# A change to a kernel

A Trainium2 kernel in raw Bass. Each change is traced through the code before it is run; then its result is given, and at the end why.

## The inputs

From the reference program:

~~~python
kernel_name = 'mk_adj_resnorm_d1_adj_r2_cd0312'
_drawn_inputs = setup_inputs
def setup_inputs(seed: int=0):
    np.random.seed(seed)
    _w = jnp.asarray
    def _rec_inputs():
        import jax
        import jax.numpy as jnp
        _gk = jax.random.key(seed)
        x = -0.000929 + 1 * jax.random.normal(jax.random.fold_in(_gk, 1), (2048, 256), jnp.float32)
        _a = jax.random.bernoulli(jax.random.fold_in(_gk, 2), 0.00390625, (2048, 2048))
        _af = _a.astype(jnp.float32)
        _af = _af * jax.random.uniform(jax.random.fold_in(_gk, 3), (2048, 2048), jnp.float32, 0.05, 5.22011)
        adj = _af
        return (x, adj)
    x, adj = _rec_inputs()
    def _L0_gnn_setup():
        import jax, jax.numpy as jnp
        import numpy as np
        N = 1024
        HID = 256
        H = 8
        key = jax.random.key(seed)
        ks = jax.random.split(key, 8)
        x = jax.random.normal(ks[0], (N, HID), dtype=jnp.float32)
        sp = jax.random.normal(ks[1], (N, N), dtype=jnp.float32)
        zero_mask = jax.random.uniform(ks[2], (N, N)) < 0.2
        spatial_encoding = jnp.where(zero_mask, 0.0, sp)
        edge_encoding = jax.random.normal(ks[3], (N, N), dtype=jnp.float32)
        s = 1.0 / np.sqrt(HID)
        Wq = jax.random.normal(ks[4], (HID, HID * H), dtype=jnp.float32) * s
        Wk = jax.random.normal(ks[5], (HID, HID * H), dtype=jnp.float32) * s
        Wv = jax.random.normal(ks[6], (HID, HID * H), dtype=jnp.float32) * s
        Wout = jax.random.normal(ks[7], (HID * H, HID), dtype=jnp.float32) * (1.0 / np.sqrt(HID * H))
        return {'x': x, 'spatial_encoding': spatial_encoding, 'edge_encoding': edge_encoding, 'Wq': Wq, 'Wk': Wk, 'Wv': Wv, 'Wout': Wout}
    _L0_gnn_all = _L0_gnn_setup()
    _L0_gnn_in = {k: v for k, v in _L0_gnn_all.items() if k in ('Wq', 'Wk', 'Wv', 'Wout')}
    del _L0_gnn_all
    return {'x': x, 'adj': adj, 'L0_gnn_Wq': _L0_gnn_in['Wq'], 'L0_gnn_Wk': _L0_gnn_in['Wk'], 'L0_gnn_Wv': _L0_gnn_in['Wv'], 'L0_gnn_Wout': _L0_gnn_in['Wout']}
def setup_inputs(seed=0):
    import zlib
    import numpy as np
    out = dict(_drawn_inputs(seed))
    spreads = {}
    factors = {}
    for name, (base, spread) in spreads.items():
        noise = np.random.default_rng([zlib.crc32(name.encode()), seed]).standard_normal(out[name].shape)
        drawn = base * np.exp(spread * noise) if base else spread * noise
        out[name] = jnp.asarray(drawn.astype(out[name].dtype))
    for name, factor in factors.items():
        out[name] = (out[name] * factor).astype(out[name].dtype)
    return out
~~~

## The kernel

This version passes the check below.

~~~python
from contextlib import ExitStack
import concourse.bass as bass
from concourse import mybir
F32 = mybir.dt.float32
F32R = mybir.dt.float32r
U8 = mybir.dt.uint8
ALU = mybir.AluOpType
ACT = mybir.ActivationFunctionType
AX_X = mybir.AxisListType.X
P = 128
BANK = 512
HI, LO = 0, 1
BIG = 2.0 ** 100
FLOOR = -1.0e6
NO_FLOOR = -(2.0 ** 120)
LOWEST = -3.0e38
EPS = 1e-5
QUAD, QUADS = 32, 4
LAG = 3
RING = 6
SLOTS = 5
def graph_attention_layernorm(nc, x, adj, wq, wk, wv, wout, out):
    N, D = x.shape
    H = wq.shape[1] // D
    C = N // (N // H)
    R = N // H
    KC = D // P
    HALVES = R // P
    TILES = C * HALVES
    BANKS = N // BANK
    TPB = BANK // P
    CHUNKS = N // P
    ALL = H * TILES
    SCALE = float(D) ** -0.5
    assert C == H and KC == 2 and HALVES == 2 and BANKS == 4 and BANK == KC * R and TILES == 16
    with ExitStack() as ctx:
        def sem(name):
            return ctx.enter_context(nc.semaphore(name))
        def sbuf(name, shape, dt=F32, where=ctx):
            return where.enter_context(nc.sbuf_tensor(name, shape, dt))
        m_dram = nc.dram_tensor("m_dram", [TILES, P, N], F32, kind="Internal").ap()
        y_acc = sbuf("y_acc", [P, TILES, D])
        ident = sbuf("ident", [P, P])
        k_split = sbuf("k_split", [P, 2, KC, N], F32R)
        v_split = sbuf("v_split", [P, CHUNKS, 2, D], F32R)
        q_split = [sbuf(f"q_split{i}", [P, 2, KC, R], F32R) for i in range(2)]
        vt_split = [sbuf(f"vt_split{i}", [P, 2, KC, R], F32R) for i in range(2)]
        before = ExitStack()
        raw_places = []
        for i in range(SLOTS + 1):
            sbuf(f"high_place{i}", [P, KC, D], where=before)
            raw_places.append(sbuf(f"raw_w{i}", [P, KC, D], where=before))
        sbuf("high_place_x", [P, HALVES, D], where=before)
        raw_x = sbuf("raw_x", [P, HALVES, D], where=before)
        raw_slot, raw_wout = raw_places[:SLOTS], raw_places[SLOTS]
        before.close()
        w_slot = [sbuf(f"w_slot{i}", [P, 2, KC, D], F32R) for i in range(SLOTS)]
        w_out = sbuf("w_out", [P, 2, KC, D], F32R)
        x_t = sbuf("x_t", [P, 2, KC, R], F32R)
        m_sb = [sbuf(f"m_sb{i}", [P, N]) for i in range(2)]
        t_p = sbuf("t_p", [P, N])
        blocks = [sbuf(f"blocks{i}", [P, N]) for i in range(2)]
        p_turned = sbuf("p_turned", [P, N])
        p_split = [sbuf(f"p_split{i}", [P, 2, N], F32R) for i in range(2)]
        adj_place = [blocks[1][:, i * BANK:(i + 1) * BANK] for i in range(BANKS)]
        def turned_place(tau):
            return blocks[0 if tau <= TILES else tau % 2]
        def turned_before(tau):
            return tau - 1 if tau <= TILES else tau - 2 if tau > TILES + 1 else None
        by_pool, by_dve = {}, {}
        for a in range(TILES * BANKS):
            t, q = divmod(a, BANKS)
            kind = by_pool if q in ((2,) if t == 0 else (0, 1, 2)) else by_dve
            kind[a] = len(kind) + 1
        zero_mark = [sbuf(f"zero_mark{i}", [P, BANK], U8) for i in range(3)]
        small = sbuf("small", [P, 180])
        taken = [0]
        def part_of_small(n):
            taken[0] += n
            return small[:, taken[0] - n:taken[0]]
        maxima = part_of_small(TILES * (BANKS + 1)).rearrange("p (t b) -> p t b", t=TILES)
        neg_max, row_sum, floor_exp, rdenom, count, no_mask = (part_of_small(TILES) for _ in range(6))
        chunk_count = part_of_small(BANKS)
        ln = sbuf("ln", [P, 144])
        bn = ln[:, 0:6]
        mean_var = ln[:, 8:8 + 2 * TILES].rearrange("p (t s) -> p t s", s=2)
        var_eps, std, rstd, newton, inv = (ln[:, 64 + i * TILES:64 + (i + 1) * TILES] for i in range(5))
        y_bank = [ctx.enter_context(nc.psum_tensor(f"y_bank{i}", [P, BANK], F32)) for i in range(2)]
        bank = [ctx.enter_context(nc.psum_tensor(f"bank{i}", [P, BANK], F32)) for i in range(RING)]
        ident_filled, ident_ready = sem("ident_filled"), sem("ident_ready")
        x_loaded = sem("x_loaded")
        w_loaded = [sem(f"w_loaded{i}") for i in range(SLOTS)]
        w_hi, w_lo = sem("w_hi"), sem("w_lo")
        wout_loaded, wout_hi, wout_lo = sem("wout_loaded"), sem("wout_hi"), sem("wout_lo")
        y_early, y_late = sem("y_early"), sem("y_late")
        projected, proj_hi = sem("projected"), sem("proj_hi")
        scores_done = sem("scores_done")
        emptied = [sem(f"emptied{i}") for i in range(RING)]
        max_ready, exp_done, floor_done = sem("max_ready"), sem("exp_done"), sem("floor_done")
        turned = sem("turned")
        shuffled = [sem(f"shuffled{i}") for i in range(QUADS)]
        p_hi, p_lo = sem("p_hi"), sem("p_lo")
        denom_ready, rdenom_ready = sem("denom_ready"), sem("rdenom_ready")
        y_done, y_half, y_added = sem("y_done"), sem("y_half"), sem("y_added")
        adj_loaded = [sem(f"adj_loaded{i}") for i in range(4)]
        marked, m_scaled, m_by_pool, m_by_dve = sem("marked"), sem("m_scaled"), sem("m_by_pool"), sem("m_by_dve")
        counted, floor_part, floors = sem("counted"), sem("floor_part"), sem("floors")
        m_stored = sem("m_stored")
        m_loaded = [sem(f"m_loaded{i}") for i in range(2)]
        bn_ready, mv_ready, ln_var, ln_std = sem("bn_ready"), sem("mv_ready"), sem("ln_var"), sem("ln_std")
        ln_step, normed, stored = sem("ln_step"), sem("normed"), sem("stored")
        adj_rows = adj.rearrange("(f p c) j -> c f p j", f=HALVES, c=C)
        x_tokens = x.rearrange("(f p c) e -> f p c e", f=HALVES, c=C)
        out_tokens = out.rearrange("(f p c) e -> f p c e", f=HALVES, c=C)
        y_tokens = y_acc[:].rearrange("p (c f) e -> p f c e", f=HALVES)
        TERMS = [(a, b, k) for k in range(KC) for a, b in ((HI, HI), (HI, LO), (LO, HI))]
        home, nth, fills = {}, {}, [0] * RING
        def give_home(key):
            r = len(home) % RING
            fills[r] += 1
            home[key] = (r, fills[r])
            if key[0] != "s":
                nth[key] = len(nth)
        w_order = {}
        def in_order(key):
            give_home(key)
            if key[0] in ("k", "q", "vt"):
                w_order[key] = len(w_order)
        LAST_Q = 2 * (C - 2)
        TURN_X = LAST_Q + 1
        FIRST_V = {(0, 3): (("vt", 0), ("vt", 1)), (1, 0): (("v", 0), ("vt", 2)), (1, 1): (("v", 1), ("vt", 3)),
                   (1, 2): (("v", 2), ("vt", 4)), (1, 3): (("v", 3), ("vt", 5)), (2, 0): (("v", 4), ("vt", 6)),
                   (2, 1): (("v", 5), ("vt", 7)), (2, 2): (("v", 6),), (2, 3): (("v", 7),)}
        LATER_V = {(1, 3): (("vt", 0),), (2, 0): (("vt", 1),), (2, 1): (("v", 0), ("vt", 2), ("v", 1), ("vt", 3)),
                   (2, 2): (("v", 2), ("vt", 4)), (2, 3): (("v", 3), ("vt", 5)), (3, 0): (("v", 4), ("vt", 6)),
                   (3, 1): (("v", 5), ("vt", 7)), (3, 2): (("v", 6), ("v", 7))}
        FIRST_K = {(0, 0): (4, 5), (0, 1): (6, 7)}
        NEXT_K = {(TILES - 1, 0): (0,), (TILES - 1, 1): (1, 2), (TILES - 1, 2): (3, 4), (TILES - 1, 3): (5, 6)}
        def due(tau, b):
            h, t = divmod(tau, TILES)
            if h >= H:
                return
            for c in FIRST_K.get((t, b), ()) if h == 0 else ((C - 1,) if (t, b) == (0, 0) else ()):
                yield "k", h, c
            if t % 2 == 0 and t <= LAST_Q and b == (2 if tau == 0 else 1):
                yield "q", h, t // 2 + 1
            for kind, c in (LATER_V if h else FIRST_V).get((t, b), ()):
                yield kind, h, c
            if h + 1 < H:
                if (t, b) == (TURN_X, 1):
                    yield "x", h + 1
                if (t, b) == (TILES - 2, 2):
                    yield "q", h + 1, 0
                for c in NEXT_K.get((t, b), ()):
                    yield "k", h + 1, c
        START = (("k", 0, 0), ("k", 0, 1), ("q", 0, 0), ("k", 0, 2), ("k", 0, 3))
        in_order(("x", 0))
        for key in START:
            in_order(key)
        w_by = {}
        for tau in range(ALL):
            for b in range(BANKS):
                in_order(("s", tau, b))
                for key in due(tau, b):
                    in_order(key)
                w_by[tau, b] = len(w_order)
        w_keys = list(w_order)
        Y_LATE = TILES // 2
        EARLY_NORM = TILES - 3
        NORM_PARTS = [slice(0, EARLY_NORM), slice(EARLY_NORM, TILES - 1), slice(TILES - 1, TILES)]
        EARLY_OUT = EARLY_NORM // 2 * 2
        def q_slot(h, c):
            return q_split[(h * C + c) % 2]
        def halves(bank_ap):
            return bank_ap[:].rearrange("p (o r) -> p o r", o=2)
        def place_of(key, part):
            kind, h = key[0], key[1]
            if kind == "x":
                return x_t[:, part]
            if kind == "k":
                return k_split[:, part, :, key[2] * R:(key[2] + 1) * R]
            if kind == "q":
                return q_slot(h, key[2])[:, part]
            if kind == "vt":
                return vt_split[key[2] % 2][:, part]
            return v_split[:, key[2] * HALVES:(key[2] + 1) * HALVES, part, :]
        def w_of(key):
            return w_slot[w_order[key] % SLOTS]
        def rows_of(w, h):
            return w[h * R:(h + 1) * R, :].rearrange("(a p) e -> p a e", p=P)
        def quad(i):
            return slice(i * QUAD, (i + 1) * QUAD)
        def m_piece(a):
            t, q = divmod(a, BANKS)
            rows = BANK // C
            return m_sb[t % 2][:].rearrange("p (c r) -> p c r", c=C)[:, :, q * rows:(q + 1) * rows]
        def by_chunk(ap):
            return ap.rearrange("p (j i b) -> p j i b", i=QUADS, b=QUAD)
        with nc.Block() as block:
            @block.sync
            def _(sp):
                src = {"k": wk, "q": wq, "vt": wv}
                def load_x(h):
                    if h:
                        sp.wait_ge(projected, nth["q", h - 1, C - 1] + 1)
                    sp.dma_start(raw_x[:], rows_of(x, h)).then_inc(x_loaded, 16)
                loaded = [0]
                def load_w(upto):
                    while loaded[0] < min(upto, len(w_keys)):
                        n = loaded[0]
                        loaded[0] = n + 1
                        key = w_keys[n]
                        if n >= SLOTS:
                            sp.wait_ge(projected, nth[w_keys[n - SLOTS]] + 1)
                        columns = src[key[0]].rearrange("(k p) n -> p k n", p=P)[:, :, key[2] * D:(key[2] + 1) * D]
                        sp.dma_start(raw_slot[n % SLOTS][:], columns).then_inc(w_loaded[n % SLOTS], 16)
                def load_wout(h):
                    if h:
                        sp.wait_ge(projected, nth["v", h - 1, C - 1] + 1)
                    sp.dma_start(raw_wout[:], rows_of(wout, h)).then_inc(wout_loaded, 16)
                def m_of(a):
                    if a in by_pool:
                        sp.wait_ge(m_by_pool, by_pool[a])
                    else:
                        sp.wait_ge(m_by_dve, by_dve[a])
                def load_adj(t, q):
                    if t >= TILES:
                        return
                    if t:
                        m_of((t - 1) * BANKS + q)
                    sp.dma_start(adj_place[q], adj_rows[t // 2, t % 2][:, q * BANK:(q + 1) * BANK]
                                 ).then_inc(adj_loaded[q], 16)
                def store_m(t):
                    m_of(t * BANKS + 2)
                    m_of(t * BANKS + 3)
                    if t:
                        sp.wait_ge(m_stored, 16 * t)
                    sp.dma_start(m_dram[t], m_sb[t % 2][:]).then_inc(m_stored, 16)
                def load_y(c_first, c_stop, loaded_sem):
                    for f in range(HALVES):
                        sp.dma_start(y_tokens[:, f, c_first:c_stop], x_tokens[f][:, c_first:c_stop]
                                     ).then_inc(loaded_sem, 16)
                def shuffle(tau, i):
                    if i == 0:
                        sp.wait_ge(turned, tau + 1)
                    if tau:
                        sp.wait_ge(p_lo, 4 * (tau - 1) + i + 1)
                    for j in range(QUADS - 1):
                        sp.dma_start(p_turned[quad(j), i * BANK:(i + 1) * BANK],
                                     turned_place(tau)[quad(i), j * BANK:(j + 1) * BANK]).then_inc(shuffled[i], 16)
                load_x(0)
                load_w(2)
                load_adj(0, 0)
                load_w(4)
                load_adj(0, 1)
                load_w(5)
                load_adj(0, 2)
                load_adj(0, 3)
                load_w(SLOTS + 2)
                for q in range(BANKS):
                    load_adj(1, q)
                load_w(SLOTS + len(START))
                load_wout(0)
                for tau in range(ALL + 1):
                    h, t = divmod(tau, TILES)
                    if h == 0:
                        store_m(t)
                    if tau == 2:
                        load_y(0, Y_LATE // 2, y_early)
                    if tau == 6:
                        load_y(Y_LATE // 2, C, y_late)
                    for i in range(QUADS):
                        if tau < ALL:
                            load_w(w_by[tau, i] + SLOTS)
                        if tau:
                            shuffle(tau - 1, i)
                        if i == 1 and t == LAST_Q and h + 1 < H:
                            load_x(h + 1)
                    if h == 0:
                        for q in range(BANKS):
                            load_adj(t + 2, q)
                    if t == 5 and h + 1 < H:
                        load_wout(h + 1)
                assert loaded[0] == len(w_keys)
                def store_out(first, stop):
                    for f in range(HALVES):
                        sp.dma_start(out_tokens[f][:, first:stop], y_tokens[:, f, first:stop]).then_inc(stored, 16)
                sp.wait_ge(normed, 8)
                store_out(0, 4)
                sp.wait_ge(normed, EARLY_NORM)
                store_out(4, EARLY_OUT // 2)
                for t in range(EARLY_OUT, TILES):
                    sp.wait_ge(normed, t + 1)
                    sp.dma_start(out_tokens[t % 2][:, t // 2], y_tokens[:, t % 2, t // 2]).then_inc(stored, 16)
                sp.wait_ge(stored, 16 * (2 * HALVES + TILES - EARLY_OUT))
            @block.tensor
            def _(pe):
                def own(key):
                    r, fill = home[key]
                    if fill > 1:
                        pe.wait_ge(emptied[r], fill - 1)
                    return bank[r]
                def wait_emptied(key):
                    r, fill = home[key]
                    pe.wait_ge(emptied[r], fill)
                def project(key, left, right):
                    dst = own(key)
                    for o in range(2):
                        for i, (a, b, k) in enumerate(TERMS):
                            mm = nc.tensor.matmul(dst[:, o * R:(o + 1) * R], left[:, a, k, o * P:(o + 1) * P],
                                                  right[:, b, k, :], start=(i == 0), stop=(i == len(TERMS) - 1))
                    mm.then_inc(projected, 1)
                def project_x(key):
                    wait_emptied(("x", key[1]))
                    pe.wait_ge(w_lo, w_order[key] + 1)
                    project(key, w_of(key), x_t)
                def project_v(key):
                    kind, h, c = key
                    pe.wait_ge(wout_lo, h + 1)
                    wait_emptied(("vt", h, c))
                    project(key, vt_split[c % 2], w_out)
                def turn_x(h):
                    dst = own(("x", h))
                    pe.wait_ge(x_loaded, 16 * (h + 1))
                    for kc in range(KC):
                        for f in range(HALVES):
                            mm = nc.tensor.transpose(dst[:, kc * R + f * P:kc * R + (f + 1) * P],
                                                     raw_x[:, f, kc * P:(kc + 1) * P], ident[:])
                    mm.then_inc(projected, 1)
                def scores(tau, b):
                    h, t = divmod(tau, TILES)
                    f = t % 2
                    dst = own(("s", tau, b))
                    q = q_slot(h, t // 2)
                    if b == 0 and f == 0:
                        wait_emptied(("q", h, t // 2))
                    if t == 0:
                        wait_emptied(("k", h, 2 * b))
                        wait_emptied(("k", h, 2 * b + 1))
                    for i, (a, kk, k) in enumerate(TERMS):
                        mm = nc.tensor.matmul(dst[:], q[:, a, k, f * P:(f + 1) * P],
                                              k_split[:, kk, k, b * BANK:(b + 1) * BANK],
                                              start=(i == 0), stop=(i == len(TERMS) - 1))
                    mm.then_inc(scores_done, 1)
                def values(tau, g):
                    h, t = divmod(tau, TILES)
                    y = y_bank[tau % 2]
                    if g == 0:
                        pe.wait_ge(p_lo, 4 * (tau + 1))
                        if tau >= 2:
                            pe.wait_ge(y_added, tau - 1)
                    if t == 0:
                        wait_emptied(("v", h, 2 * g))
                        wait_emptied(("v", h, 2 * g + 1))
                    for j in range(TPB * g, TPB * (g + 1)):
                        hi, lo = (p_split[tau % 2][:, part, j * P:(j + 1) * P] for part in (HI, LO))
                        first, last = j == 0, j == CHUNKS - 1
                        if first:
                            nc.tensor.matmul(y[:], hi, v_split[:, j].rearrange("p s d -> p (s d)"),
                                             start=True, stop=False)
                        nc.tensor.matmul(y[:, 0:D], lo, v_split[:, j, HI], start=False, stop=False)
                        if not first:
                            mm = nc.tensor.matmul(y[:], hi, v_split[:, j].rearrange("p s d -> p (s d)"),
                                                  start=False, stop=last)
                    if g == BANKS - 1:
                        mm.then_inc(y_done, 1)
                pe.wait_ge(ident_ready, 1)
                turn_x(0)
                for key in START:
                    project_x(key)
                for tau in range(ALL + LAG):
                    for g in range(BANKS):
                        if tau < ALL:
                            scores(tau, g)
                        for key in due(tau, g):
                            if key[0] == "x":
                                turn_x(key[1])
                            elif key[0] == "v":
                                project_v(key)
                            else:
                                project_x(key)
                        if tau >= LAG:
                            values(tau - LAG, g)
            @block.gpsimd
            def _(pool):
                nc.gpsimd.memset(t_p[:, 0:P], 1.0).then_inc(ident_filled, 1)
                pool.wait_ge(ident_filled, 1)
                nc.gpsimd.affine_select(out=ident[:], in_=t_p[:, 0:P], compare_op=ALU.is_equal, fill=0.0, base=0,
                                        pattern=[[-1, P]], channel_multiplier=1).then_inc(ident_ready, 1)
                split = [0]
                def lo_w(upto):
                    while split[0] < min(upto, len(w_keys)):
                        n = split[0]
                        split[0] = n + 1
                        w = w_slot[n % SLOTS]
                        pool.wait_ge(w_hi, n + 1)
                        nc.gpsimd.tensor_tensor(w[:, LO], raw_slot[n % SLOTS][:], w[:, HI].bitcast(F32),
                                                ALU.subtract).then_inc(w_lo, 1)
                def lo_wout(h):
                    pool.wait_ge(wout_hi, h + 1)
                    nc.gpsimd.tensor_tensor(w_out[:, LO], raw_wout[:], w_out[:, HI].bitcast(F32),
                                            ALU.subtract).then_inc(wout_lo, 1)
                def lo_p(tau, i):
                    hi, lo = (by_chunk(p_split[tau % 2][:, part])[:, :, i, :] for part in (HI, LO))
                    pool.wait_ge(p_hi, 4 * tau + i + 1)
                    nc.gpsimd.tensor_tensor(lo, p_turned[:, i * BANK:(i + 1) * BANK].rearrange(
                        "p (j b) -> p j b", b=QUAD), hi.bitcast(F32), ALU.subtract).then_inc(p_lo, 1)
                def add_adj(t, q):
                    a = t * BANKS + q
                    pool.wait_ge(m_scaled, by_pool[a])
                    nc.gpsimd.tensor_tensor(m_piece(a), m_piece(a), adj_place[q].rearrange("p (r c) -> p c r", c=C),
                                            ALU.add).then_inc(m_by_pool, 1)
                lo_w(3)
                for key in START:
                    lo_w(w_order[key] + 4)
                    if key == START[2]:
                        add_adj(0, 2)
                for tau in range(ALL + LAG):
                    t = tau % TILES
                    for b in range(BANKS):
                        if 2 <= tau < ALL + 2 and b < 2:
                            lo_p(tau - 2, 2 * b)
                            lo_p(tau - 2, 2 * b + 1)
                        if tau + 1 < TILES and b:
                            add_adj(t + 1, b - 1)
                        for key in due(tau, b):
                            if key in w_order:
                                lo_w(w_order[key] + 3)
                    if t == 0 and tau < ALL:
                        lo_wout(tau // TILES)
            @block.scalar
            def _(act):
                split = [0]
                def hi_w(upto):
                    while split[0] < min(upto, len(w_keys)):
                        n = split[0]
                        split[0] = n + 1
                        w = w_slot[n % SLOTS]
                        act.wait_ge(w_loaded[n % SLOTS], 16 * (n // SLOTS + 1))
                        nc.scalar.activation(w[:, HI], raw_slot[n % SLOTS][:], ACT.Copy).then_inc(w_hi, 1)
                def hi_wout(h):
                    act.wait_ge(wout_loaded, 16 * (h + 1))
                    nc.scalar.activation(w_out[:, HI], raw_wout[:], ACT.Copy).then_inc(wout_hi, 1)
                def hi_of(key):
                    act.wait_ge(projected, nth[key] + 1)
                    nc.scalar.activation(place_of(key, HI), halves(bank[home[key][0]]), ACT.Copy,
                                         scale=SCALE / 2 if key[0] == "q" else 1.0).then_inc(proj_hi, 1)
                def exp_tile(tau):
                    t = tau % TILES
                    act.wait_ge(max_ready, tau + 1)
                    nc.scalar.activation(t_p[:], t_p[:], ACT.Exp, bias=neg_max[:, t:t + 1], scale=1.0,
                                         accum_out=row_sum[:, t:t + 1]).then_inc(exp_done, 1)
                    nc.scalar.activation(floor_exp[:, t:t + 1], maxima[:, t, BANKS:BANKS + 1], ACT.Exp,
                                         bias=neg_max[:, t:t + 1], scale=1.0).then_inc(floor_done, 1)
                def hi_p(tau, i):
                    if i == 0 and tau >= 2:
                        act.wait_ge(y_done, tau - 1)
                    act.wait_ge(shuffled[i], 64 * (tau + 1))
                    nc.scalar.activation(by_chunk(p_split[tau % 2][:, HI])[:, :, i, :],
                                         p_turned[:, i * BANK:(i + 1) * BANK].rearrange("p (j b) -> p j b", b=QUAD),
                                         ACT.Copy).then_inc(p_hi, 1)
                def sqrt_of(part, tiles):
                    act.wait_ge(ln_var, part + 1)
                    nc.scalar.activation(std[:, tiles], var_eps[:, tiles], ACT.Sqrt).then_inc(ln_std, 1)
                def load_m(tau):
                    if tau == TILES:
                        act.wait_ge(m_stored, 16 * TILES)
                    act.dma_start(m_sb[tau % 2][:], m_dram[tau % TILES]).then_inc(m_loaded[tau % 2], 16)
                def scale_mark(t, q):
                    a = t * BANKS + q
                    if t >= 2:
                        act.wait_ge(m_stored, 16 * (t - 1))
                        act.wait_ge(max_ready, t - 1)
                    act.wait_ge(marked, a + 1)
                    nc.scalar.activation(m_piece(a), zero_mark[q % 2][:].rearrange("p (r c) -> p c r", c=C), ACT.Copy,
                                         scale=-BIG).then_inc(m_scaled, 1)
                def shuffle(tau, i):
                    if i == 0:
                        act.wait_ge(turned, tau + 1)
                    if tau:
                        act.wait_ge(p_lo, 4 * (tau - 1) + i + 1)
                    j = QUADS - 1
                    act.dma_start(p_turned[quad(j), i * BANK:(i + 1) * BANK],
                                  turned_place(tau)[quad(i), j * BANK:(j + 1) * BANK]).then_inc(shuffled[i], 16)
                hi_w(1)
                hi_of(("x", 0))
                hi_w(3)
                for key in START:
                    hi_of(key)
                    hi_w(w_order[key] + 4)
                    if key == START[2]:
                        scale_mark(0, 2)
                for tau in range(ALL + LAG):
                    h, t = divmod(tau, TILES)
                    if 1 <= tau <= ALL:
                        exp_tile(tau - 1)
                    if TILES <= tau + 1 < ALL:
                        load_m(tau + 1)
                    for b in range(BANKS):
                        if 2 <= tau < ALL + 2 and b < 2:
                            hi_p(tau - 2, 2 * b)
                            hi_p(tau - 2, 2 * b + 1)
                        if tau + 1 < TILES and b < 3:
                            scale_mark(t + 1, b)
                        for key in due(tau, b):
                            hi_of(key)
                            if key in w_order:
                                hi_w(w_order[key] + 3)
                        if 1 <= tau <= ALL and b == 2:
                            for i in range(QUADS):
                                shuffle(tau - 1, i)
                    if t == 0 and tau < ALL:
                        hi_wout(h)
                    if tau == ALL:
                        sqrt_of(0, NORM_PARTS[0])
                sqrt_of(1, NORM_PARTS[1])
                sqrt_of(2, NORM_PARTS[2])
            @block.vector
            def _(dve):
                def lo_of(key):
                    r = home[key][0]
                    dve.wait_ge(proj_hi, nth[key] + 1)
                    hi = place_of(key, HI).bitcast(F32)
                    if key[0] == "q":
                        nc.vector.scalar_tensor_tensor(out=place_of(key, LO), in0=halves(bank[r]), scalar=SCALE / 2,
                                                       in1=hi, op0=ALU.mult, op1=ALU.subtract
                                                       ).then_inc(emptied[r], 1)
                    else:
                        nc.vector.tensor_tensor(place_of(key, LO), halves(bank[r]), hi, ALU.subtract
                                                ).then_inc(emptied[r], 1)
                def score(tau, b):
                    r, t = home["s", tau, b][0], tau % TILES
                    dve.wait_ge(scores_done, BANKS * tau + b + 1)
                    if b == 0 and tau >= TILES:
                        dve.wait_ge(m_loaded[tau % 2], 16 * (tau // 2 - TILES // 2 + 1))
                    if b == 0 and tau:
                        dve.wait_ge(turned, tau)
                    if tau < TILES and b == 0:
                        dve.wait_ge(m_by_pool, by_pool[tau * BANKS + 2])
                        dve.wait_ge(m_by_dve, by_dve[tau * BANKS + 3])
                    nc.vector.tensor_tensor_reduce(out=t_p[:, b * BANK:(b + 1) * BANK], in0=bank[r][:],
                                                   in1=m_sb[tau % 2][:, b * BANK:(b + 1) * BANK], scale=2.0,
                                                   scalar=LOWEST, op0=ALU.add, op1=ALU.max,
                                                   accum_out=maxima[:, t, b:b + 1]).then_inc(emptied[r], 1)
                def row_max(tau):
                    t = tau % TILES
                    for b in range(BANKS):
                        r, fill = home["s", tau, b]
                        dve.wait_ge(emptied[r], fill)
                    if tau < TILES:
                        dve.wait_ge(floors, tau + 1)
                    nc.vector.tensor_reduce(neg_max[:, t:t + 1], maxima[:, t], AX_X, ALU.max,
                                            negate=True).then_inc(max_ready, 1)
                def turn(tau):
                    if tau and turned_before(tau) is not None:
                        for i in range(QUADS):
                            dve.wait_ge(shuffled[i], 64 * (turned_before(tau) + 1))
                    elif tau:
                        dve.wait_ge(m_by_pool, len(by_pool))
                        dve.wait_ge(m_by_dve, len(by_dve))
                    dve.wait_ge(exp_done, tau + 1)
                    nc.vector.transpose(turned_place(tau)[:].rearrange("p (q j b) -> p j q b", q=QUADS, b=QUAD),
                                        t_p[:].rearrange("p (j q b) -> p j q b", q=QUADS, b=QUAD)
                                        ).then_inc(turned, 1)
                def denominator(tau):
                    t = tau % TILES
                    dve.wait_ge(floor_done, tau + 1)
                    nc.vector.scalar_tensor_tensor(out=row_sum[:, t:t + 1], in0=floor_exp[:, t:t + 1],
                                                   scalar=count[:, t:t + 1], in1=row_sum[:, t:t + 1],
                                                   op0=ALU.mult, op1=ALU.add).then_inc(denom_ready, 1)
                    dve.wait_ge(denom_ready, tau + 1)
                    nc.vector.reciprocal(rdenom[:, t:t + 1], row_sum[:, t:t + 1]).then_inc(rdenom_ready, 1)
                def add_y(tau):
                    t = tau % TILES
                    y = y_acc[:, t, :]
                    if tau == 0:
                        dve.wait_ge(y_early, 32)
                    if tau == Y_LATE:
                        dve.wait_ge(y_late, 32)
                    dve.wait_ge(rdenom_ready, tau + 1)
                    dve.wait_ge(y_done, tau + 1)
                    nc.vector.scalar_tensor_tensor(out=y, in0=y_bank[tau % 2][:, 0:D], scalar=rdenom[:, t:t + 1], in1=y,
                                                   op0=ALU.mult, op1=ALU.add).then_inc(y_half, 1)
                    dve.wait_ge(y_half, tau + 1)
                    nc.vector.scalar_tensor_tensor(out=y, in0=y_bank[tau % 2][:, D:2 * D], scalar=rdenom[:, t:t + 1],
                                                   in1=y, op0=ALU.mult, op1=ALU.add).then_inc(y_added, 1)
                def build(t, q):
                    a = t * BANKS + q
                    mark = zero_mark[q % 2 if a in by_pool else 2]
                    dve.wait_ge(adj_loaded[q], 16 * (t + 1))
                    if t:
                        dve.wait_ge(counted, t)
                    if a in by_pool and by_pool[a] > 2:
                        dve.wait_ge(m_scaled, by_pool[a] - 1)
                    if a in by_dve and by_dve[a] > 1:
                        dve.wait_ge(m_by_dve, by_dve[a] - 1)
                    nc.vector.tensor_scalar(mark[:], adj_place[q], 0.0, None, ALU.is_equal, ALU.add,
                                            accum_out=chunk_count[:, q:q + 1]).then_inc(marked, 1)
                    if a in by_dve:
                        if t >= 2:
                            dve.wait_ge(m_stored, 16 * (t - 1))
                        dve.wait_ge(marked, a + 1)
                        nc.vector.scalar_tensor_tensor(
                            out=m_piece(a), in0=mark[:].rearrange("p (r c) -> p c r", c=C), scalar=-BIG,
                            in1=adj_place[q].rearrange("p (r c) -> p c r", c=C),
                            op0=ALU.mult, op1=ALU.add).then_inc(m_by_dve, 1)
                    if q == BANKS - 1:
                        nc.vector.tensor_reduce(count[:, t:t + 1], chunk_count, AX_X, ALU.add).then_inc(counted, 1)
                        dve.wait_ge(counted, t + 1)
                        nc.vector.tensor_scalar(no_mask[:, t:t + 1], count[:, t:t + 1], 0.0, NO_FLOOR,
                                                ALU.is_equal, ALU.mult).then_inc(floor_part, 1)
                        dve.wait_ge(floor_part, t + 1)
                        nc.vector.tensor_scalar(maxima[:, t, BANKS:BANKS + 1], no_mask[:, t:t + 1], FLOOR, None,
                                                ALU.add).then_inc(floors, 1)
                def moments(t):
                    dve.wait_ge(y_added, (H - 1) * TILES + t + 1)
                    if t:
                        dve.wait_ge(mv_ready, t)
                    nc.vector.bn_stats(bn, y_acc[:, t, :]).then_inc(bn_ready, 1)
                    dve.wait_ge(bn_ready, t + 1)
                    nc.vector.bn_aggr(mean_var[:, t, :], bn).then_inc(mv_ready, 1)
                def all_vars(part, tiles):
                    dve.wait_ge(mv_ready, tiles.stop)
                    nc.vector.tensor_scalar(var_eps[:, tiles], mean_var[:, tiles, 1], EPS, None,
                                            ALU.add).then_inc(ln_var, 1)
                def inverse_std(part, tiles):
                    dve.wait_ge(ln_std, part + 1)
                    nc.vector.reciprocal(rstd[:, tiles], std[:, tiles]).then_inc(ln_step, 1)
                    dve.wait_ge(ln_step, 5 * part + 1)
                    nc.vector.tensor_tensor(newton[:, tiles], rstd[:, tiles], rstd[:, tiles],
                                            ALU.mult).then_inc(ln_step, 1)
                    dve.wait_ge(ln_step, 5 * part + 2)
                    nc.vector.tensor_tensor(inv[:, tiles], newton[:, tiles], var_eps[:, tiles],
                                            ALU.mult).then_inc(ln_step, 1)
                    dve.wait_ge(ln_step, 5 * part + 3)
                    nc.vector.tensor_scalar(newton[:, tiles], inv[:, tiles], -0.5, 1.5, ALU.mult,
                                            ALU.add).then_inc(ln_step, 1)
                    dve.wait_ge(ln_step, 5 * part + 4)
                    nc.vector.tensor_tensor(inv[:, tiles], newton[:, tiles], rstd[:, tiles],
                                            ALU.mult).then_inc(ln_step, 1)
                    dve.wait_ge(ln_step, 5 * part + 5)
                def normalise(tiles):
                    for t in range(tiles.start, tiles.stop):
                        nc.vector.tensor_scalar(y_acc[:, t, :], y_acc[:, t, :], mean_var[:, t, 0:1], inv[:, t:t + 1],
                                                ALU.subtract, ALU.mult).then_inc(normed, 1)
                lo_of(("x", 0))
                for q in range(BANKS):
                    build(0, q)
                    lo_of(START[q])
                lo_of(START[BANKS])
                for tau in range(ALL + LAG + 1):
                    t = tau % TILES
                    if tau > LAG:
                        add_y(tau - LAG - 1)
                        if tau - LAG - 1 >= (H - 1) * TILES:
                            moments((tau - LAG - 1) % TILES)
                    if tau + 1 < TILES:
                        build(t + 1, 0)
                    if 1 <= tau <= ALL:
                        turn(tau - 1)
                    for b in range(BANKS):
                        if tau < ALL:
                            score(tau, b)
                            if b == 0 and tau:
                                denominator(tau - 1)
                            if b == BANKS - 1:
                                row_max(tau)
                            if tau + 1 < TILES and b < BANKS - 1:
                                build(t + 1, b + 1)
                        for key in due(tau, b):
                            lo_of(key)
                    if tau == ALL:
                        denominator(tau - 1)
                        all_vars(0, NORM_PARTS[0])
                    if tau == ALL + 1:
                        inverse_std(0, NORM_PARTS[0])
                        normalise(NORM_PARTS[0])
                    if tau == ALL + LAG - 1:
                        all_vars(1, NORM_PARTS[1])
                        inverse_std(1, NORM_PARTS[1])
                        normalise(NORM_PARTS[1])
                all_vars(2, NORM_PARTS[2])
                inverse_std(2, NORM_PARTS[2])
                normalise(NORM_PARTS[2])
_INS = ["x", "adj", "L0_gnn_Wq", "L0_gnn_Wk", "L0_gnn_Wv", "L0_gnn_Wout"]
def kernel(**inputs):
    import numpy as _np
    import concourse.bacc as _bacc
    from concourse.bass_utils import run_bass_kernel_spmd as _run
    nc = _bacc.Bacc("TRN2", target_bir_lowering=False, num_devices=1)
    arrays, args = {}, []
    for name in _INS:
        a = _np.ascontiguousarray(inputs[name])
        arrays[f"in_{name}_dram"] = a
        args.append(nc.dram_tensor(f"in_{name}_dram", a.shape, mybir.dt.from_np(a.dtype), kind="ExternalInput").ap())
    args.append(nc.dram_tensor("out_0_dram", inputs["x"].shape, F32, kind="ExternalOutput").ap())
    graph_attention_layernorm(nc, *args)
    r = _run(nc, [arrays], core_ids=[0])
    return r.results[0]["out_0_dram"]
~~~

## The check

Each version is built for the chip and then run in the instruction-level simulator with its race detector on. The run must end, and the outputs must be finite and agree with the reference within bounds. A version can fail by a data race, a semaphore race, a deadlock, NaN or inf, wrong values, a read of memory that it has not written, or a refusal by the build. The simulator fills memory that was never written with NaN and refuses most reads of bytes that still belong to an earlier tile. The race detector takes semaphore waits and drains, with what follows from them, as order. Queue order serves between TensorE's matmuls and transposes, except in the row-tile case below; on another engine it does not order a compute instruction's write after an earlier compute instruction's read, whatever the distance. It also counts as data races, when nothing orders them, two engines on one PSUM bank and 32-partition quadrant, reads included; two matmuls from different row tiles of one tiling mode into one bank and quadrant; and two Pool instructions in which different Q7 cores both read or both write the same 16 partitions, the cores being counted from each operand's start partition. A wait on an engine's compute instruction covers its earlier compute instructions. Most reads of SBUF or PSUM bytes last written under another tensor's name are refused, padding included.

## Change 1, to the kernel above

~~~diff
--- before.py
+++ after.py
@@ -70,7 +70,7 @@
         by_pool, by_dve = {}, {}
         for a in range(TILES * BANKS):
             t, q = divmod(a, BANKS)
-            kind = by_pool if q in ((2,) if t == 0 else (0, 1, 2)) else by_dve
+            kind = by_pool if q in ((2,) if t == 0 else (1, 2, 3)) else by_dve
             kind[a] = len(kind) + 1
         zero_mark = [sbuf(f"zero_mark{i}", [P, BANK], U8) for i in range(3)]
         small = sbuf("small", [P, 180])
@@ -231,8 +231,8 @@
                     sp.dma_start(adj_place[q], adj_rows[t // 2, t % 2][:, q * BANK:(q + 1) * BANK]
                                  ).then_inc(adj_loaded[q], 16)
                 def store_m(t):
-                    m_of(t * BANKS + 2)
-                    m_of(t * BANKS + 3)
+                    for a in (t * BANKS, t * BANKS + 2, t * BANKS + 3):
+                        m_of(a)
                     if t:
                         sp.wait_ge(m_stored, 16 * t)
                     sp.dma_start(m_dram[t], m_sb[t % 2][:]).then_inc(m_stored, 16)
@@ -265,6 +265,7 @@
                     h, t = divmod(tau, TILES)
                     if h == 0:
                         store_m(t)
+                        load_adj(t + 2, 0)
                     if tau == 2:
                         load_y(0, Y_LATE // 2, y_early)
                     if tau == 6:
@@ -277,7 +278,7 @@
                         if i == 1 and t == LAST_Q and h + 1 < H:
                             load_x(h + 1)
                     if h == 0:
-                        for q in range(BANKS):
+                        for q in range(1, BANKS):
                             load_adj(t + 2, q)
                     if t == 5 and h + 1 < H:
                         load_wout(h + 1)
@@ -422,7 +423,7 @@
                             lo_p(tau - 2, 2 * b)
                             lo_p(tau - 2, 2 * b + 1)
                         if tau + 1 < TILES and b:
-                            add_adj(t + 1, b - 1)
+                            add_adj(t + 1, b)
                         for key in due(tau, b):
                             if key in w_order:
                                 lo_w(w_order[key] + 3)
@@ -500,7 +501,7 @@
                         if 2 <= tau < ALL + 2 and b < 2:
                             hi_p(tau - 2, 2 * b)
                             hi_p(tau - 2, 2 * b + 1)
-                        if tau + 1 < TILES and b < 3:
+                        if tau + 1 < TILES and b:
                             scale_mark(t + 1, b)
                         for key in due(tau, b):
                             hi_of(key)
@@ -536,8 +537,8 @@
                     if b == 0 and tau:
                         dve.wait_ge(turned, tau)
                     if tau < TILES and b == 0:
-                        dve.wait_ge(m_by_pool, by_pool[tau * BANKS + 2])
-                        dve.wait_ge(m_by_dve, by_dve[tau * BANKS + 3])
+                        dve.wait_ge(m_by_pool, max(n for a, n in by_pool.items() if a // BANKS == tau))
+                        dve.wait_ge(m_by_dve, max(n for a, n in by_dve.items() if a // BANKS == tau))
                     nc.vector.tensor_tensor_reduce(out=t_p[:, b * BANK:(b + 1) * BANK], in0=bank[r][:],
                                                    in1=m_sb[tau % 2][:, b * BANK:(b + 1) * BANK], scale=2.0,
                                                    scalar=LOWEST, op0=ALU.add, op1=ALU.max,
@@ -605,6 +606,7 @@
                             in1=adj_place[q].rearrange("p (r c) -> p c r", c=C),
                             op0=ALU.mult, op1=ALU.add).then_inc(m_by_dve, 1)
                     if q == BANKS - 1:
+                        dve.wait_ge(marked, a + 1)
                         nc.vector.tensor_reduce(count[:, t:t + 1], chunk_count, AX_X, ALU.add).then_inc(counted, 1)
                         dve.wait_ge(counted, t + 1)
                         nc.vector.tensor_scalar(no_mask[:, t:t + 1], count[:, t:t + 1], 0.0, NO_FLOOR,
~~~

### Trace

1. Hunks, in order.
   - `by_pool`/`by_dve`: for t≥1, pieces q=1,2,3 go to Pool and q=0 to Vector. Tile 0 keeps q=2 on Pool and 0,1,3 on Vector.
   - `store_m`: waits on pieces 0, 2 and 3.
   - sync loop: `load_adj(t + 2, 0)` moves to just after `store_m(t)`, and the tail loop starts at q=1.
   - Pool: `add_adj(t + 1, b)` for b=1..3.
   - Scalar: `scale_mark(t + 1, b)` for b=1..3.
   - `score`: waits on the tile's highest Pool and Vector counts.
   - `build`: a new `marked` wait before the `chunk_count` reduce.

2. Numbering. by_pool: a=2→1, 5→2, 6→3, 7→4, 9→5, ..., 63→46. by_dve: 0→1, 1→2, 3→3, 4→4, 8→5, ..., 60→18. Scalar issues scale_mark as a=2,5,6,7,9,...; Pool adds in that order; Vector builds 0,1,3,4,8. Each of m_scaled, m_by_pool and m_by_dve has one incrementing engine whose order matches its numbers, so no wait can be met by the wrong increment.

3. Are the mark buffers reused safely? Pool pieces use `zero_mark[q % 2]`, now 1,0,1 per tile. a=5 has by_pool 2, so the `> 2` guard skips the wait; buffer 1 has had no earlier user, since tile 0's q=1 and q=3 use buffer 2. a=6 (buffer 0, last used by a=2) waits m_scaled≥2. a=7 (buffer 1, last used by a=5) waits ≥3. a=9 (buffer 1 again, directly after a=7) waits ≥4, which is a=7's own scale. `scale_mark` reads the same q%2 index. Buffer 2 at a=4 waits m_by_dve≥3, the read by a=3. Closed.

4. `chunk_count`. With q=3 on Pool, the former `marked` wait inside `if a in by_dve` no longer runs for it. The Trainium skill says back-to-back Vector instructions do not make a read-after-write safe. The added `dve.wait_ge(marked, a + 1)` stands before the reduce and covers all four accumulator columns. The next tile's write has `counted` ≥ t. Closed.

5. Vector's write to `m_piece(4t)` now comes at the start of iteration t-1. Who last read `m_sb[t % 2]`? The store of t-2, covered by m_stored≥16*(t-1), and score(t-2) on Vector itself, where queue order would not be enough. `row_max(t-2)` ran `dve.wait_ge(emptied[r], fill)` for all four banks at the end of iteration t-2, before this build. At t=2: score(0,0..3) are waited in row_max(0), and build(2,0) follows at tau=1. Scalar's q=3 write has m_stored≥16*(t-1) and max_ready≥t-1, and max_ready follows those emptied waits. Pieces are disjoint 64-wide slices of r in each of the 8 c groups. Closed.

6. Readers of the mask. score(0,0) waits m_by_pool≥1 and m_by_dve≥3. score(1,0) waits ≥4 and ≥4. score(15,0) waits 46 and 18. The Pool count is in order, so q=1 and q=2 are covered. `store_m(0)` waits dve 1, pool 1, dve 3; `store_m(1)` waits dve 4, pool 3, pool 4. Every piece is covered.

7. Reuse of `adj_place`. `load_adj(t+2,0)` waits m_by_dve for a=4(t+1), the fused multiply-add that reads the place, itself after a `marked` wait on the comparison. Places 1..3 wait for the Pool add, which waits on m_scaled, which waits on `marked`. One load per place is in flight, so adj_loaded[q] cannot mix. turn(17), the first to overwrite blocks[1], waits 46 and 18, covering all final reads. The moved call returns at once for t+2≥16. Closed.

8. Can the moved load deadlock sync ahead of shuffle(tau-1)? It needs build(tau+1,0), which Vector issues before turn(tau-1). That build needs adj_loaded[0] from sync iteration tau-1 and m_stored≥16*tau from store_m(tau-1). Earlier Vector work needs add_y(tau-4) and turn(tau-2), whose shuffles are tau-4 and tau-3, issued by sync no later than iteration tau-2. Weights: at the end of sync tau-1, w_by[tau-1,3]+5 are loaded, while Scalar in iteration tau-1 asks at most w_by[tau-1,3]+2. At tau=0, load_adj(2,0) needs a=4, whose input load_adj(1,0) went out before the loop. No cycle.

9. Can the shift of scale and add make a cycle among Scalar, Vector and Pool? Take tau=1. Vector: build(2,0); turn(0); score(1,0); build(2,1) with m_scaled≥4, met by scale(1,3) in Scalar's tau=0, b=3. Scalar at b=0 only does hi_of for that step's keys. Then build(2,2) needs m_scaled≥5, which is scale(2,1) at Scalar b=1, waiting marked≥10, from build(2,1). build(2,3) needs scale(2,2) at b=2, preceded by hi_of for due(1,1), whose lo_of partners precede build(2,3) on Vector. scale(2,3) at b=3 waits on build(2,3), which does not need it. hi_of for due(1,2) needs only bank emptying six allocations back, already passed.

10. Pool at b=1 does lo_p, then add(t+1,1), waiting on Scalar's scale at the same b. Scalar gets there after hi_of for due(tau,0), whose w_lo, or wout_lo for a `v` key, Pool already produced at b=0 or earlier. At b=3 the add needs scale(t+1,3), and Scalar's shuffle at b=2 needs p_lo made at Pool b=0 and 1. At tau=0, lo_wout follows add(1,3), which needs only Scalar b=3, before hi_wout. The last trip, tau=14, prepares tile 15 the same way; sync's store_m(15) at tau=15 then finds 46 and 18. No cycle.

11. Operands: Pool adds and Scalar scales at q=3 use the same SBUF dtypes and views as q=1, no PSUM. The value is still -BIG*mark + adj, and no tile size changes.

12. Weighing: no fault was met. The riskiest new access is Vector's early write of m_piece(4t) over a buffer that score(t-2) read; the emptied waits in `row_max` and the m_stored wait close it. Next is the reduce of chunk_count, closed by the added `marked` wait. A cycle missed in the four-engine interleaving is the remaining risk. The forecast is a pass.

Verdict before the run: it passes the check (chance of passing: 91 in 100).

### Result

The version passed the check.

## Why change 1 passed

A near version failed with a data race:

~~~text
RaceCondition: Single-core race (core 0)
READ(small) without proper synchronization with prior op WRITE(small) which is DVE instruction #31, but this READ is only synchronized with DVE instructions through #26.
Prior Instruction I-20361 : DVE TensorScalarPtr wait:S[m_scaled]>=3 out=[dt.uint8@zero_mark1_set:[[512, 128], [1, 512]], dt.float32@small_set+179:[[180, 128], [1, 1]]] in=[dt.float32@blocks1_set+1536:[[2048, 128], [1, 512]], 0] op0=AluOpType.is_equal reverse0=False op1=AluOpType.add reverse1=False apply_transpose=False is_tensor_scalar_addr=False is_scalar_tensor_tensor=False is_tensor_tensor_scan=False negate_second_output=False  update:S[marked]++1
[cut]
~~~

From that version to this one:

~~~diff
--- before.py
+++ after.py
@@ -607,4 +607,5 @@
                             op0=ALU.mult, op1=ALU.add).then_inc(m_by_dve, 1)
                     if q == BANKS - 1:
+                        dve.wait_ge(marked, a + 1)
                         nc.vector.tensor_reduce(count[:, t:t + 1], chunk_count, AX_X, ALU.add).then_inc(counted, 1)
                         dve.wait_ge(counted, t + 1)
~~~

The easiest place to break is tile 1's `chunk_count` reduce. Piece q=3 used to be in `by_dve` for every tile, so `dve.wait_ge(marked, a + 1)` inside `if a in by_dve` stood between the comparison that writes column 3 and the `tensor_reduce`. The change moves q=3 to Pool for t≥1, so that branch is skipped. The reduce would then directly follow the comparison that writes its last input. The added `dve.wait_ge(marked, a + 1)` before the reduce restores the order.

The near version lacks only that line. Its message names the writer: `small_set+179` is `chunk_count` column 3 (176 columns come before `chunk_count`), `blocks1_set+1536` is `adj_place[3]`, and `S[m_scaled]>=3` is the wait of a=7, whose `by_pool` number is 4. The writer is therefore the comparison in `build(1, 3)`. The cut message does not print the reader, but in the code only the `tensor_reduce` reads `chunk_count`. Tile 0 keeps q=3 on Vector and its old wait.

The rule comes from the message, which asks for synchronization with #31 where only #26 is covered. The Trainium skill agrees: a Vector instruction's result read by the next one without a semaphore can be stale. What the near version would return on a chip is not run.

The trace in hindsight. Step 4 decided it: it found the lost `marked` wait and the line that replaces it.

Two claims in step 9 are false. "Scalar at b=0 only does hi_of for that step's keys": at tau=1, `due` yields ("v", 0, 0) and ("vt", 0, 2), so Scalar also runs `hi_w` for the second. "needs only bank emptying six allocations back": `due(1, 2)` is ("v", 0, 2) and ("vt", 0, 4), so the projections also wait on `wout_lo`, the emptied `vt` bank and `w_lo`. Neither adds a cycle.

The pass settles in the simulator the deadlock doubts of steps 8 to 10 and the early `m_piece` write of step 5.

To carry over. When a piece of work moves to another engine's branch, list the waits inside the branch it leaves, and check whether a later instruction on the old engine, such as a reduce over accumulator columns, relied on one of them.
